# A change to a kernel

A Trainium2 kernel in raw Bass. Each change is traced through the code before it is run; then its result is given, and at the end why.

## The inputs

From the reference program:

~~~python
kernel_name = 'mk_seq_preln_d1_jaxref_r4_7b3357'
~~~

The reference program's inputs, by name, type and shape:

~~~text
L0_attn_x: float32 [16, 512, 512]
L0_attn_Wqkv: float32 [512, 1536]
L0_attn_bqkv: float32 [1536]
L0_attn_Wo: float32 [512, 512]
L0_attn_bo: float32 [512]
L0_ffn_router_w: float32 [32, 512]
L0_ffn_e_bias: float32 [32]
L0_ffn_W_gate: float32 [32, 512, 256]
L0_ffn_W_up: float32 [32, 512, 256]
L0_ffn_W_down: float32 [32, 256, 512]
L0_ffn_shared_gate: float32 [512, 512]
L0_ffn_shared_up: float32 [512, 512]
L0_ffn_shared_down: float32 [512, 512]
~~~

## The kernel

This version passes the check below. Parts that the changes do not touch are left out, as marked.

~~~python
from contextlib import ExitStack
import numpy as np
import concourse.bass as bass
from concourse import mybir
F32 = mybir.dt.float32
F16 = mybir.dt.float16
BF16 = mybir.dt.bfloat16
I32 = mybir.dt.int32
ALU = mybir.AluOpType
ACT = mybir.ActivationFunctionType
AX = mybir.AxisListType
P = 128
BATCH, SEQ, D = 16, 512, 512
TOKENS = BATCH * SEQ
LATE = BATCH - 2
TT = SEQ // P
DK = D // P
# ... lines 18 to 20 left out
SCALE = float(HD) ** -0.5
# ... lines 22 to 28 left out
CS = -(-CAP // P)
CAPP = CS * P
# ... lines 31 to 34 left out
WS = 2.0 ** 6
XS = 2.0 ** 10
AS = 2.0 ** 8
QS = 2.0 ** 5
# ... lines 39 to 47 left out
LOW, HIGH = -3.0e38, 3.0e38
# ... lines 49 to 67 left out
        ends, at = {}, 0
# ... lines 69 to 132 left out
    out, at, rank = [], 0, 0
    whole = not isinstance(i, int)
    for kind, n, pieces, *back in plan_of(i).groups:
        if kind in PROJ:
# ... lines 137 to 153 left out
    at = 2 * n + (kind in ("k", "up")) if kind in ("q", "k", "gate", "up") else n
# ... lines 155 to 164 left out
def need(eng, sem, count):
    if not isinstance(count, int) or count > 0:
        eng.wait_ge(sem, count)
def setup(nc, a, c, begin):
    with ExitStack() as ctx:
        sem = lambda n: ctx.enter_context(nc.semaphore(n))
        zeroed, made = sem("setup_zeroed"), sem("setup_made")
# ... lines 172 to 181 left out
        def _(pool):
            pool.memset(c["ident"][:, :], 0.0)
# ... lines 184 to 186 left out
            pool.memset(c["zeros"][:, :, :], 0.0).then_inc(zeroed, 1)
            pool.wait_ge(zeroed, 1)
            pool.affine_select(out=c["ident"][:, :], in_=c["ident"][:, :], compare_op=ALU.not_equal, fill=1.0,
# ... lines 190 to 196 left out
            pool.iota(c["eoff_i"], pattern=[[CAPP, E]], base=1, channel_multiplier=0)
            pool.iota(c["fill_i"], pattern=[[P, CS], [1, P]], base=TOKENS, channel_multiplier=0).then_inc(made, 1)
            pool.memset(c["ones"][:, :], 1.0)
            pool.memset(c["half"][:, :], -0.5)
# ... lines 201 to 208 left out
        def _(dve):
# ... lines 210 to 212 left out
            empty = c["zeros"][0:E, 0:2, :].rearrange("e a n -> e (a n)")[:, 0:2 * CAPP].rearrange("e (s w) -> e s w", w=2)
            dve.tensor_copy(empty[:, :, 0], c["fill_i"].rearrange("e c p -> e (c p)"))
def weight_of(a, n):
    if n < 3:
        return a["Wqkv"][:, n * D:(n + 1) * D].rearrange("(k p) n -> p k n", p=P)
# ... lines 218 to 222 left out
ROW_SLOT = {slot: hg for hg, slot in enumerate((4, 12, 32, 35))}
# ... lines 224 to 230 left out
        sp.dma_start(raw[name], a[of].rearrange(rows_of, p=P)[e]).then_inc(loaded, 16)
def sequences(nc, a, c, e_, ps, begin, ahead):
    with ExitStack() as ctx:
        sem = lambda n: ctx.enter_context(nc.semaphore(n))
        x2n_stored, slots_scattered = sem("x2n_stored"), sem("slots_scattered")
        xin_loaded = [sem(f"xin_loaded{t}") for t in range(TT)]
        xres_loaded = [sem(f"xres_loaded{t}") for t in range(TT)]
        out_stored = ahead["out_stored"]
        qk_done, gu_done = sem("qk_done"), sem("gu_done")
        done = {"q": qk_done, "k": qk_done, "gate": gu_done, "up": gu_done}
        for n in ("xT", "v", "out", "router", "pos", "down"):
            done[n] = sem(n + "_done")
        x1_ready, gate_used, pos_used = sem("x1_ready"), sem("gate_used"), sem("pos_used")
        xT_ready, v_ready = sem("xT_ready"), sem("v_ready")
        x_rows_hi, x_rows, x_turned = sem("x_rows_hi"), sem("x_rows"), sem("x_turned")
        x2_rows_hi, x2_rows, x2_turned = sem("x2_rows_hi"), sem("x2_rows"), sem("x2_turned")
        qk_read, qk_split = sem("qk_read"), sem("qk_split")
        stacked = [sem(f"stacked{g}") for g in range(2)]
        tanh_ready, glu_ready = sem("tanh_ready"), sem("glu_ready")
        xT_hi, hT_hi, h_ready = sem("xT_hi"), sem("hT_hi"), sem("h_ready")
        s_done, s_read, nm_ready = sem("s_done"), sem("s_read"), sem("nm_ready")
        nm_placed = [sem("nm_placed0"), sem("nm_placed1")]
        st_done, exp_done, tri_done = sem("st_done"), sem("exp_done"), sem("tri_done")
        sums_done, shift_ready, shift_exp, rden_ready = sem("sums_done"), sem("shift_ready"), sem("shift_exp"), sem("rden_ready")
        den_done, den_read, o_done, att_done = sem("den_done"), sem("den_read"), sem("o_done"), sem("att_done")
        inv_ready, inv_stored, inv_spread = sem("inv_ready"), sem("inv_stored"), sem("inv_spread")
        aT_hi, aT_ready = sem("aT_hi"), sem("aT_ready")
        ln1_stats, ln1_normed = sem("ln1_stats"), sem("ln1_normed")
        ln2_stats, ln2_normed = sem("ln2_stats"), sem("ln2_normed")
        rstd1_ready, rstd2_ready = sem("rstd1_ready"), sem("rstd2_ready")
        out_ready, bias_added = sem("out_ready"), sem("bias_added")
        sig_exp, sel_ready, dest_ready = sem("sig_exp"), sem("sel_ready"), sem("dest_ready")
        dve_chain = sem("dve_chain")
        weight_hi, weight_lo, bias_scaled = sem("weight_hi"), sem("weight_lo"), sem("bias_scaled")
        tables_written, direct_loaded = sem("tables_written"), sem("direct_loaded")
        bv_spread, bv_done, bo_ready, rows_made = sem("bv_spread"), sem("bv_done"), sem("bo_ready"), sem("rows_made")
        raw_loaded = begin["raw_loaded"]
        split = [both(c["wqkv"], ALL, ALL, slice(n * D, (n + 1) * D)) for n in range(3)]
        split += [both(c[n], ALL, ALL, ALL) for n in ("wo", "sgT", "suT", "sdT", "rwT")]
        spread = c["att"][:, :].rearrange("p (k m) -> p k m", k=DK)
        block = ctx.enter_context(nc.Block())
        x_v = a["x"].rearrange("b (t p) d -> b p t d", p=P)
        x2n_v = a["x2n"][0:TOKENS, :].rearrange("(b t p) d -> b p t d", b=BATCH, p=P)
        out_v = a["out"][0:TOKENS, :].rearrange("(b t p) d -> b p t d", b=BATCH, p=P)
        def turns(eng, turn):
            for i in range(BATCH + 2):
                turn(i, i % 2, i < BATCH, 0 < i <= BATCH, i >= 2, i + 1 < BATCH)
        def done_wait(eng, kind, m, s):
            eng.wait_ge(done[kind], number(kind, m, s))
        def bank_wait(eng, kind, m, s):
            if kind == "out":
                eng.wait_ge(x1_ready, s * TT + m + 1)
            elif kind == "xT":
                eng.wait_ge(xT_ready, s * TT + m + 1)
            elif kind in ("q", "k"):
                eng.wait_ge(qk_read, number(kind, m, s) * 2)
            elif kind == "v":
                eng.wait_ge(v_ready, s * TT + m + 1)
            elif kind == "router":
                eng.wait_ge(sig_exp, s + 1)
            elif kind == "gate":
                eng.wait_ge(gate_used, s * IB + m + 1)
            elif kind == "up":
                eng.wait_ge(glu_ready, s * IB + m + 1)
            elif kind == "pos":
                eng.wait_ge(pos_used, s + 1)
            elif kind == "down":
# ... lines 298 to 304 left out
        def x_row(t):
            return c["rows_" + ("q", "k")[t // 2]][:, t % 2, :, :].rearrange("p h n -> p (h n)")
        def x2_row(s, t):
            return x_row(t) if s == BATCH - 1 else c["rows_h"][:, t, :, :].rearrange("p h n -> p (h n)")
        def x2_home(s):
            return "xT" if s == LATE else "x2T"
        def residual(s):
            return c["v"][s % 2] if s == LATE else c["xres"]
        def turned(name, t):
            return c[name + "_both"][:, :, :, t * P:(t + 1) * P].rearrange("p h k t -> p (h k) t")
        def stack(eng, name, n, half):
            groups, part = slice(half * SHG, (half + 1) * SHG), {"q": (0, 1, 0), "k": (0, 0, 1)}[name][n]
            for h in range(GH):
                eng.dma_start(c["stack_" + name][n * HD:(n + 1) * HD, groups, h, :],
                              c["split_" + name][part][h * HD:(h + 1) * HD, groups, :]).then_inc(stacked[half], 16)
        @block.sync
        def _(sp):
            def load_residual(i, t, fin):
                if i - 1 == LATE:
                    sp.wait_ge(o_done, (LATE + 1) * HG)
                elif fin:
                    sp.wait_ge(out_stored[t], (min(i - 2, LATE - 1) + 1) * 16)
# ... lines 327 to 350 left out
            def stack_ready(s, half):
                sp.wait_ge(qk_split, s * 2 * HG + (half + 1) * 2 * SHG)
                if not in_first(s):
                    sp.wait_ge(st_done, ((s - 1) * HG + (half + 1) * SHG) * FILLS)
                elif half == 1:
# ... lines 356 to 359 left out
                    for n in range(3):
                        stack(sp, name, n, 0)
            def load_next(i, fin):
                b = i - 2
                if in_first(i):
# ... lines 365 to 372 stand in the diff
                    sp.dma_start(c["xin"][:, t, :], x_v[i + 1][:, t, :]).then_inc(xin_loaded[t], 16)
            def turn_x(s):
                sp.wait_ge(done["v"], s * TT)
                for t in range(TT):
                    sp.wait_ge(x_rows, (s - 1) * TT + t + 1)
                    sp.dma_start(turned("xT", t), x_row(t), transpose=True).then_inc(x_turned, 16)
            def turn_x2(b):
                if b == LATE:
                    sp.wait_ge(done["v"], BATCH * TT)
                else:
                    need(sp, gu_done, min(b, LATE) * 2 * IB)
# ... lines 384 to 389 stand in the diff
                if summed:
                    spread_inverses(i - 1, 0)
                if attn:
                    place_maxima(i - 1, 1)
                if summed:
                    store_inverses(i - 1, 1)
                if fin and not attn:
                    sp.wait_ge(st_done, BATCH * HG * FILLS)
# ... lines 398 to 406 stand in the diff
                    spread_inverses(i - 1, 1)
                if attn:
                    place_maxima(i - 1, 2)
                if proj and not in_first(i):
                    stacks(i)
                if in_first(i):
                    load_next(i, fin)
# ... lines 414 to 429 left out
                if fin and b != LATE:
                    if b > LATE:
                        for t in range(TT):
                            store(LATE, t)
                        sp.wait_ge(slots_scattered, BATCH * TT * TOPK * 16)
# ... lines 435 to 440 left out
                for t in range(1, TT):
                    if proj:
                        stack(sp, "k", t - 1, 1)
                    if attn:
                        load_residual(i, t - 1, fin)
                    if fin and b != LATE:
                        store(b, t)
                if attn:
                    load_residual(i, TT - 1, fin)
# ... lines 450 to 457 left out
            direct = [
                (c["bvT"][:, :], a["bvT"]),
                (c["bo"][:, :], a["bo"].rearrange("(o n) -> o n", o=1).broadcast_to([P, D])),
                (c["ebias"][:, :], a["e_bias"].rearrange("(o n) -> o n", o=1).broadcast_to([P, E])),
            ]
            for to, at in direct:
# ... lines 464 to 472 stand in the diff
        @block.tensor
        def _(pe):
            ident = c["ident"][:, :]
            WEIGHT = {"q": 0, "k": 1, "v": 2, "out": WO, "router": RW, "gate": SG, "up": SU, "down": SD}
            def value_bias():
                pe.wait_ge(bv_spread, DK)
                pe.wait_ge(raw_loaded[WO], 16)
                for k in range(DK):
                    last = pe.matmul(ps["o"][:, :], spread[:, k, :], c["raw"][WO][:, k, :], start=k == 0, stop=k == DK - 1)
                last.then_inc(bv_done, 1)
            def dense(i, slot, groups, before):
                hit = [(n, g) for n, g in enumerate(groups) if g[2] <= slot < g[2] + g[3]]
# ... lines 485 to 494 left out
                if kind == "out":
                    if m == 0:
                        pe.wait_ge(aT_ready, s * HG + k + 1)
                    last = product(pe, bank[:, :], both(c["aT"], ALL, k, blk), both(c["wo"], ALL, k, ALL), k == 0, k == DK - 1)
                elif kind == "xT":
                    pe.wait_ge(ln1_normed, s * TT + m + 1)
                    for j in range(DK):
                        last = pe.transpose(bank[:, j * P:(j + 1) * P], c["xin"][:, m, j * P:(j + 1) * P], ident)
                elif kind in ("q", "k"):
# ... lines 504 to 508 left out
                    off = (kind == "k") * D + m * P
                    last = product(pe, bank[:, :], both(c["wqkv"], ALL, k, slice(off, off + P)), both(c["xT"], ALL, k, ALL), k == 0, k == DK - 1)
                elif kind == "v":
                    last = product(pe, bank[:, :], both(c["xT"], ALL, k, blk), both(c["wqkv"], ALL, k, slice(2 * D, 3 * D)), k == 0, k == DK - 1)
                elif kind == "router":
                    if k == 0:
                        pe.wait_ge(x2_turned, (s + 1) * TT * 16)
                    for j in range(DK):
                        last = product(pe, bank[:, k * E:(k + 1) * E], both(c[x2_home(s)], ALL, j, slice(k * P, (k + 1) * P)),
                                       both(c["rwT"], ALL, j, ALL), j == 0, j == DK - 1)
                elif kind in ("gate", "up"):
                    w = c["sgT"] if kind == "gate" else c["suT"]
                    last = product(pe, bank[:, :], both(w, ALL, k, blk), both(c[x2_home(s)], ALL, k, ALL), k == 0, k == DK - 1)
                elif kind == "pos":
# ... lines 523 to 529 left out
                elif kind == "down":
# ... lines 531 to 535 left out
            def scores(s, hg, f):
# ... lines 537 to 541 left out
                for h, qt, at, cols in S_FILL[f]:
                    last = pe.matmul(bank[:, at:at + cols], c["stack_q"][0:SROWS, hg, h, qt * P:(qt + 1) * P],
                                     c["stack_k"][0:SROWS, hg, h, 0:cols], start=True, stop=True)
                last.then_inc(s_done, 1)
            def scores_T(s, hg, f):
# ... lines 547 to 555 left out
                for h, kt, at, cols in ST_FILL[f]:
                    last = pe.matmul(bank[:, at:at + cols], c["stack_k"][0:SROWS + 1, hg, h, kt * P:(kt + 1) * P],
                                     c["stack_q"][0:SROWS + 1, hg, h, kt * P:kt * P + cols], start=True, stop=True)
# ... lines 559 to 578 left out
            def table_turned():
# ... lines 580 to 582 left out
                for w in range(2):
                    pe.transpose(banks[w][:, 0:nr], e_["split"][:, w, :], ident[0:nr, 0:nr]).then_inc(ahead["table_T"], 1)
                for w in range(2):
                    pe.transpose(banks[2 + w][:, 0:nr], e_["twice"][:, w, :], ident[0:nr, 0:nr]).then_inc(ahead["table_T"], 1)
            def turn(i, par, proj, attn, fin, nxt):
                plan, groups, before = plan_of(i), schedule(i), before_turn(i)
                for slot in range(plan.slots):
# ... lines 590 to 603 left out
                    if i == BATCH + 1 and slot == TABLE_SLOT:
                        table_turned()
            first = before_turn(0)
            for t in range(TT):
                dense(-1, 0, [("xT", t, 0, 1, t % DENSE, 0)], first[0:1] if t >= DENSE else [])
            turns(pe, turn)
        @block.scalar
        def _(act):
            def copies(par, slot, groups):
# ... lines 613 to 617 left out
                if kind == "xT":
                    done_wait(act, kind, m, s)
                    act.activation(c["xT"][0][:, :, m * P:(m + 1) * P], bank[:, :].rearrange("p (k t) -> p k t", k=DK),
                                   ACT.Copy, scale=XS).then_inc(xT_hi, 1)
                elif kind in ("q", "k"):
# ... lines 623 to 629 left out
                    for to in (c["glu"][:, n % 2, :], c["split_" + kind][0][:, m, :]):
                        act.activation(to, bank[:, :], ACT.Identity, bias=c["bqk"][:, f:f + 1],
                                       scale=QS / (XS * WS)).then_inc(qk_read, 1)
                elif kind == "v":
# ... lines 634 to 636 left out
                    act.activation(c["v"][par][:, m, :], bank[:, :], ACT.Copy, scale=1.0 / (XS * WS)).then_inc(v_ready, 1)
                elif kind == "router":
                    done_wait(act, kind, m, s)
                    act.activation(c["sig"][:, :, :].rearrange("p t e -> p (t e)"), bank[:, 0:TT * E], ACT.Exp,
                                   scale=-1.0 / (XS * WS)).then_inc(sig_exp, 1)
                elif kind == "gate":
                    done_wait(act, kind, m, s)
                    if m >= 2 or s > LATE:
                        act.wait_ge(h_ready, s * IB + m - 1)
                    else:
                        act.wait_ge(qk_split, 2 * HG * (min(s + 3, BATCH) if isinstance(s, int) else s + 3))
                    act.activation(c["glu"][:, m % 2, :], bank[:, :], ACT.Tanh, scale=0.5 / (XS * WS)).then_inc(tanh_ready, 1)
                if kind == "up" and m > 0:
                    h_hi(s, m - 1)
            def norm(x, to, mv, rstd, count, normed):
                act.wait_ge(rstd, count * 3)
                act.activation(to, x, ACT.Identity, bias=mv[:, 0:1], scale=mv[:, 1:2]).then_inc(normed, 1)
            def norm1(s, t):
                norm(c["xin"][:, t, :], c["xin"][:, t, :], c["mv1"][:, t, :], rstd1_ready, s * TT + t + 1, ln1_normed)
            def norm2(s, t):
                norm(c["xres"][:, t, :], c["x2n"][:, t, :], c["mv2"][:, t, :], rstd2_ready, s * TT + t + 1, ln2_normed)
            def row_hi(s, t):
# ... lines 659 to 661 left out
                act.activation(x_row(t)[:, 0:D], c["xin"][:, t, :], ACT.Copy, scale=XS).then_inc(x_rows_hi, 1)
            def row2_hi(s, t):
                if t == 0 and s > LATE:
                    for half in range(2):
                        act.wait_ge(stacked[half], BATCH * STACK_DMAS * 16)
                elif t == 0:
                    need(act, done["down"], s * TT)
                act.wait_ge(ln2_normed, s * TT + t + 1)
                act.activation(x2_row(s, t)[:, 0:D], c["x2n"][:, t, :], ACT.Copy, scale=XS).then_inc(x2_rows_hi, 1)
# ... lines 671 to 676 stand in the diff
                n = (s * HG + hg) * FILLS + f
                if f == 0:
                    need(act, o_done, s * HG + hg)
                if f == 0 and 0 < s * HG + hg <= HG:
                    act.wait_ge(den_done, s * HG + hg)
# ... lines 682 to 690 left out
                act.activation(to, at, ACT.Exp, scale=SCALE / (QS * QS)).then_inc(exp_done, 1)
            def sums(s, hg, f):
# ... lines 693 to 696 left out
                for h, qt, at, cols in S_FILL[f]:
                    x, m = c["junk"][:, JUNK_AT[f], at:at + cols], h * TT + qt
                    last = act.activation(x, x, ACT.Exp, scale=-1.0, bias=c["nmax"][:, hg % 2, m:m + 1], accum_out=c["sums"][:, hg % 2, m:m + 1])
# ... lines 700 to 703 left out
            def att_hi(s, hg):
# ... lines 705 to 707 left out
                act.activation(c["aT"][0][:, hg, :], c["att"][:, :], ACT.Copy).then_inc(aT_hi, 1)
            def turn(i, par, proj, attn, fin, nxt):
                plan, groups = plan_of(i), schedule(i)
                for slot in range(plan.slots):
# ... lines 712 to 722 left out
                    if fin and slot in plan.hi2:
                        row2_hi(i - 2, plan.hi2[slot])
                    if fin and slot in plan.last_h:
# ... lines 726 to 741 left out
            def weights_hi(place):
                n = SPLIT_ORDER[place]
                act.wait_ge(raw_loaded[n], 16)
                act.activation(split[n][0], c["raw"][n], ACT.Copy, scale=WS).then_inc(weight_hi, 1)
# ... lines 746 to 750 left out
            for t in range(TT):
                copies(0, 0, [("xT", t, 0, 1, t % DENSE, 0)])
# ... lines 753 to 755 left out
            act.wait_ge(o_done, BATCH * HG)
            act.wait_ge(ahead["w_loaded"][0], 3 * 16)
            for name, _ in WEIGHTS:
                act.activation(ahead["split"][name][0], ahead["raw"][0][name], ACT.Copy, scale=WS).then_inc(ahead["w_hi"], 1)
        @block.vector
        def _(dve):
# ... lines 762 to 773 left out
            flat = lambda t: t[:, :, :].rearrange("p t e -> p (t e)")
            def route_sigmoid(i):
                dve.wait_ge(sig_exp, i - 1)
                left(dve.tensor_scalar_add(flat(c["sig"]), flat(c["sig"]), 1.0))
            def route_scores(i):
                taken()
                left(dve.reciprocal(flat(c["sig"]), flat(c["sig"])))
# ... lines 781 to 784 left out
            def route_pairs(i):
                s4 = flat(c["sc"]).rearrange("p (g e) -> p g e", e=GE)
# ... lines 787 to 817 left out
            def route_mask(i):
                taken()
                for t in range(TT):
                    last = dve.tensor_tensor(c["mval"][:, t, 0:E].rearrange("p (g e) -> p g e", e=GE),
                                             c["sc"][:, t, :].rearrange("p (g e) -> p g e", e=GE),
                                             c["gmask"][:, t, :].unsqueeze(2).broadcast_to([P, NG, GE]), ALU.mult)
# ... lines 824 to 844 left out
            def route_chosen(i):
                taken()
                dve.tensor_tensor(flat(c["wgt"]), flat(c["sig"]), flat(c["sel"]), ALU.mult)
# ... lines 848 to 857 left out
            def route_scaled(i):
                taken()
                link(dve.tensor_scalar_mul(c["wsum"][:, :], c["wsum"][:, :], ROUTE_SCALE / 2 / (HS * WS)))
                left(dve.tensor_tensor(c["wgt"][:, :, :], c["wgt"][:, :, :], c["wsum"][:, :].unsqueeze(2).broadcast_to([P, TT, E]), ALU.mult))
# ... lines 862 to 864 left out
            def dest_keys(s, bank):
                n = TT * E
                dve.scalar_tensor_tensor(flat(c["eout"])[:, 0:n], bank[:, 0:n], float(CAP), flat(c["sel"]), ALU.is_lt, ALU.mult)
# ... lines 868 to 907 left out
            def copies(slot, groups):
# ... lines 909 to 913 left out
                if kind == "out":
# ... lines 915 to 917 left out
                    dve.scalar_tensor_tensor(x1, bank[:, :], 1.0 / (AS * WS), x1, ALU.mult, ALU.add).then_inc(x1_ready, 1)
                    dve.wait_ge(x1_ready, s * TT + m + 1)
                    statistics(x1, c["stats2"][:, m, :], c["mv2"][:, m, :]).then_inc(ln2_stats, 1)
                elif kind == "xT":
                    dve.wait_ge(xT_hi, s * TT + m + 1)
                    cols = slice(m * P, (m + 1) * P)
                    dve.scalar_tensor_tensor(c["xT"][1][:, :, cols], bank[:, :].rearrange("p (k t) -> p k t", k=DK), XS,
                                             c["xT"][0][:, :, cols], ALU.mult, ALU.subtract).then_inc(xT_ready, 1)
                elif kind == "gate":
                    dve.wait_ge(tanh_ready, s * IB + m + 1)
                    glu = c["glu"][:, m % 2, :]
                    dve.scalar_tensor_tensor(glu, glu, 1.0, bank[:, :], ALU.add, ALU.mult).then_inc(gate_used, 1)
                elif kind == "up":
# ... lines 931 to 933 left out
                    dve.scalar_tensor_tensor(glu, bank[:, :], HS / (XS * WS) ** 2, glu, ALU.mult, ALU.mult).then_inc(glu_ready, 1)
                    if m > 0:
                        h_lo(s, m - 1)
                elif kind == "down":
                    done_wait(dve, kind, m, s)
                    x1 = residual(s)[:, m, :]
                    dve.scalar_tensor_tensor(x1, bank[:, :], 0.5 / (HS * WS), x1, ALU.mult, ALU.add).then_inc(out_ready, 1)
            def row_lo(s, t):
                dve.wait_ge(x_rows_hi, (s - 1) * TT + t + 1)
                hi, lo = x_row(t)[:, 0:D], x_row(t)[:, D:2 * D]
                dve.scalar_tensor_tensor(lo, c["xin"][:, t, :], XS, hi, ALU.mult, ALU.subtract).then_inc(x_rows, 1)
            def row2_lo(s, t):
                dve.wait_ge(x2_rows_hi, s * TT + t + 1)
                hi, lo = x2_row(s, t)[:, 0:D], x2_row(s, t)[:, D:2 * D]
                dve.scalar_tensor_tensor(lo, c["x2n"][:, t, :], XS, hi, ALU.mult, ALU.subtract).then_inc(x2_rows, 1)
            def h_lo(s, m):
                dve.wait_ge(hT_hi, s * IB + m + 1)
                dve.tensor_tensor(c["hT"][1][:, m, :], c["glu"][:, m % 2, :], c["hT"][0][:, m, :], ALU.subtract).then_inc(h_ready, 1)
            def maxima(s, hg, f):
# ... lines 953 to 956 left out
                for h, qt, at, cols in S_FILL[f]:
                    last = dve.tensor_tensor_reduce(
                        out=c["junk"][:, JUNK_AT[f], at:at + cols], in0=ps["scores"][f % 2][:, at:at + cols], in1=c["maskrow"][:, SEQ - cols:SEQ],
                        scale=-SCALE / (QS * QS), scalar=HIGH, op0=ALU.add, op1=ALU.min,
                        accum_out=c["nmax"][:, hg % 2, h * TT + qt:h * TT + qt + 1])
                last.then_inc(s_read, 1)
            def maxima_T(s, hg):
# ... lines 964 to 971 left out
                dve.scalar_tensor_tensor(shift, c["nm16"][:, :], KAPPA, nmax[:, 0:GH * TT], ALU.mult, ALU.subtract).then_inc(shift_ready, 1)
            def inverses(s, hg):
# ... lines 974 to 976 left out
                link(dve.tensor_tensor(c["shift"][:, hg % 2, :], c["shift"][:, hg % 2, :], c["sums"][:, hg % 2, :], ALU.mult))
# ... lines 978 to 982 left out
            def divide(s, hg):
# ... lines 984 to 993 left out
                dve.scalar_tensor_tensor(c["att"][:, :], ps["o"][:, :], AS, c["att"][:, :], ALU.mult, ALU.mult).then_inc(att_done, 1)
            def normalise(s, hg):
                dve.wait_ge(o_done, s * HG + hg + 1)
                dve.wait_ge(inv_spread, ((s - 1) * HG + hg + 1) * 16)
                dve.scalar_tensor_tensor(c["att"][:, :], ps["o"][:, :], AS, c["att"][:, :], ALU.mult, ALU.mult).then_inc(att_done, 1)
            def att_lo(s, hg):
                dve.wait_ge(aT_hi, s * HG + hg + 1)
                dve.tensor_tensor(c["aT"][1][:, hg, :], c["att"][:, :], c["aT"][0][:, hg, :], ALU.subtract).then_inc(aT_ready, 1)
            def table_split():
# ... lines 1003 to 1006 left out
                dve.tensor_scalar(e_["twice"][:, 0, 0:LASTC], pairs_v[:, 0:LASTC, 0], 2.0, None, ALU.mult).then_inc(ahead["table_split"], 1)
                dve.tensor_scalar(e_["twice"][:, 0, LASTC:P], pairs_v[:, 0:LASTC, 0], 2.0, 1.0, ALU.mult, ALU.add).then_inc(ahead["table_split"], 1)
# ... lines 1009 to 1017 left out
                dve.tensor_copy(e_["at"][:, :], banks[0][:, 0:E * CS]).then_inc(table_ready, 1)
# ... lines 1019 to 1022 left out
                dve.tensor_copy(e_["at"][:, last], banks[2][:, last]).then_inc(table_ready, 1)
                dve.tensor_copy(e_["w"][:, last], banks[3][:, last]).then_inc(table_ready, 1)
            def turn(i, par, proj, attn, fin, nxt):
# ... lines 1026 to 1028 left out
                for slot in range(plan.slots):
# ... lines 1030 to 1046 left out
                    if i == BATCH + 1 and slot == TABLE_SLOT:
                        table_split()
                    copies(slot, groups)
                    if i == BATCH + 1 and slot == TABLE_SLOT:
# ... lines 1051 to 1053 left out
                    if fin and slot in plan.last_h:
                        h_lo(i - 2 - plan.last_h[slot], IB - 1)
                    if fin and slot >= plan.route_from:
# ... lines 1057 to 1071 left out
                    if fin and slot in plan.lo2:
                        row2_lo(i - 2, plan.lo2[slot])
                chain["turn"] += chain["links"]
            def first_steps(slot):
                if slot - 1 in SPLIT_SLOT:
                    weights_lo(SPLIT_SLOT[slot - 1])
                if slot == BV_SPREAD:
                    dve.wait_ge(direct_loaded, 16 * 3)
                    for k in range(DK):
# ... lines 1081 to 1088 left out
            def weights_lo(place):
                n = SPLIT_ORDER[place]
                dve.wait_ge(weight_hi, place + 1)
                dve.scalar_tensor_tensor(split[n][1], c["raw"][n], WS, split[n][0], ALU.mult, ALU.subtract).then_inc(weight_lo, 1)
# ... lines 1093 to 1097 left out
            for t in range(TT):
                copies(0, [("xT", t, 0, 1, t % DENSE, 0)])
# ... lines 1100 to 1103 left out
            for n, (name, _) in enumerate(WEIGHTS):
                dve.wait_ge(ahead["w_hi"], n + 1)
                dve.scalar_tensor_tensor(ahead["split"][name][1], ahead["raw"][0][name], WS, ahead["split"][name][0],
                                         ALU.mult, ALU.subtract).then_inc(ahead["w_ready"], 1)
        @block.gpsimd
        def _(pool):
            def scales(mv, rstd, count):
                pool.tensor_scalar(mv[:, 1:2], mv[:, 1:2], EPS, None, ALU.add).then_inc(rstd, 1)
                pool.wait_ge(rstd, count * 3 - 2)
                pool.tensor_tensor(mv[:, 1:2], mv[:, 1:2], c["half"][:, :], ALU.pow).then_inc(rstd, 1)
                pool.wait_ge(rstd, count * 3 - 1)
                pool.tensor_scalar(mv[:, 0:1], mv[:, 0:1], mv[:, 1:2], -1.0, ALU.mult, ALU.mult).then_inc(rstd, 1)
            def scales1(s, t):
                pool.wait_ge(ln1_stats, s * TT + t + 1)
                scales(c["mv1"][:, t, :], rstd1_ready, s * TT + t + 1)
            def scales2(s, t):
                pool.wait_ge(ln2_stats, s * TT + t + 1)
                scales(c["mv2"][:, t, :], rstd2_ready, s * TT + t + 1)
# ... lines 1122 to 1128 stand in the diff
            def qk_lo(s, kind, m):
                n = 2 * m + (kind == "k")
                pool.wait_ge(qk_read, (s * 2 * HG + n + 1) * 2)
                hi, lo = both(c["split_" + kind], ALL, m, ALL)
                pool.tensor_tensor(lo, c["glu"][:, n % 2, :], hi, ALU.subtract).then_inc(qk_split, 1)
# ... lines 1134 to 1153 left out
            def turn(i, par, proj, attn, fin, nxt):
                plan = plan_of(i)
                for slot in range(plan.slots):
                    if fin and slot in plan.bias:
# ... lines 1158 to 1162 left out
                    if fin and slot in plan.scale2:
                        scales2(i - 2, plan.scale2[slot])
                    if fin and slot in plan.ln2:
# ... lines 1166 to 1169 left out
                        m, n = plan.scatter[slot]
                        scatter(i - 3 + m, n)
            for t in range(TT):
                scales1(0, t)
            turns(pool, turn)
# ... lines 1175 to 1181 stand in the diff
                pool.indirect_dma_start(
                    out=e_["xg"][0][0:r, ch, :], out_offset=None, in_=a["x2n"],
                    in_offset=bass.IndirectOffsetOnAxis(ap=e_["gidx"][0][0:r, ch:ch + 1], axis=0)).then_inc(ahead["gathered"][0], 16)
def experts(nc, a, e_, ps, ahead):
    with ExitStack() as ctx:
        sem = lambda n: ctx.enter_context(nc.semaphore(n))
# ... lines 1188 to 1194 stand in the diff
        block = ctx.enter_context(nc.Block())
        rows = lambda ch: P if ch < CS - 1 else LASTC
        out_halves = a["out"].rearrange("t (h d) -> (t h) d", h=2)
        arrived = lambda e, q, n: (e + 2 - q) * (n * 8)
        def experts_of(eng, expert):
# ... lines 1200 to 1210 left out
        def _(pool):
            def gather(e, q):
                pool.wait_ge(gidx_ready, e + 1)
                for ch in range(CS):
                    r = rows(ch)
                    pool.indirect_dma_start(
                        out=e_["xg"][q][0:r, ch, :], out_offset=None, in_=a["x2n"],
                        in_offset=bass.IndirectOffsetOnAxis(ap=e_["gidx"][q][0:r, ch:ch + 1], axis=0)).then_inc(gathered[q], 16)
            gather(1, 1)
            pool.wait_ge(xT_done, CS)
            gather(2, 0)
            def expert(e, q, more):
                if more == 3:
                    pool.wait_ge(xT_done, (e + 2) * CS)
                    gather(e + 3, 1 - q)
                if is_first(e, 1):
                    for t in range(TT):
                        pool.wait_ge(ahead["out_stored"][t], 16 * BATCH)
# ... lines 1229 to 1231 left out
                for ch in range(CS):
                    pool.wait_ge(y_ready, e * CS + ch + 1)
                    to, of = (a["out"], e_["y"][q][:, ch, :]) if ch < CS - 1 else (out_halves, e_["y"][q][:, ch, 0:D // 2])
                    pool.indirect_dma_start(
                        out=to, out_offset=bass.IndirectOffsetOnAxis(ap=e_["sidx"][q][:, ch:ch + 1], axis=0),
# ... lines 1237 to 1239 left out
        @block.tensor
        def _(pe):
            T_BANK = (ps["dense"][2], ps["scores"][1], ps["scores"][0])
            Y_BANK = (ps["dense"][0], ps["dense"][1], ps["o"])
            def transposes(e, q, ch):
# ... lines 1245 to 1258 stand in the diff
                    for n, w in enumerate(("wg", "wu")):
                        if j == 0:
                            pe.wait_ge(w_ready, e * 3 + n + 1)
                        for k in range(DK):
                            last = product(pe, ps["scores"][2 * j + n][:, 0:CAP], both(e_[w][q], ALL, k, slice(j * P, (j + 1) * P)),
                                           both(e_["xT"][q], ALL, k, ALL), k == 0, k == DK - 1)
# ... lines 1265 to 1272 left out
                for j in range(JB):
                    pe.wait_ge(h_ready, e * JB + j + 1)
                    for ch in range(CS - 1):
                        if j == 0 and not is_first(e, 1):
                            pe.wait_ge(y_ready, (e - 1) * CS + ch + 1)
                        last = product(pe, Y_BANK[ch][:, :], both(e_["hT"], ALL, j, slice(ch * P, (ch + 1) * P)), both(e_["wd"][q], ALL, j, ALL),
# ... lines 1279 to 1283 left out
                for j in range(JB):
                    h, w = both(e_["hT"], ALL, j, slice((CS - 1) * P, CAP)), both(e_["wd"][q], ALL, j, ALL)
                    for n, (hh, ww) in enumerate(((h[0], w[0]), (h[0], w[1]), (h[1], w[0]))):
                        for half in range(2):
                            last = pe.matmul(Y_BANK[CS - 1][half * LASTC:(half + 1) * LASTC, 0:D // 2], hh, ww[:, half * (D // 2):(half + 1) * (D // 2)],
# ... lines 1289 to 1292 left out
        def _(act):
            T_BANK = (ps["dense"][2], ps["scores"][1], ps["scores"][0])
            Y_BANK = (ps["dense"][0], ps["dense"][1], ps["o"])
            def weights_hi(e, q, n):
# ... lines 1297 to 1299 left out
                if not is_first(e, 2):
                    if n == 0:
                        act.wait_ge(gu_done, (e - 1) * 2 * JB)
                    elif n == 2:
                        act.wait_ge(y_done, (e - 1) * CS)
                act.activation(e_[name][q][0], e_["raw_" + name][q], ACT.Copy, scale=WS).then_inc(w_hi, 1)
# ... lines 1306 to 1313 stand in the diff
            def hidden(e, j):
                act.wait_ge(glu_ready, e * 2 * JB + 2 * j + 2)
                act.activation(e_["hT"][0][:, j, :], e_["glu"][:, j, :], ACT.Copy, scale=HS / (XS * WS) ** 2).then_inc(h_hi, 1)
            for ch in range(CS):
                copies(0, 0, ch)
            def expert(e, q, more):
# ... lines 1320 to 1336 left out
                for ch in range(CS):
                    act.wait_ge(y_done, e * CS + ch + 1)
                    cols = D if rows(ch) == P else D // 2
                    act.activation(e_["y"][q][:, ch, 0:cols], Y_BANK[ch][:, 0:cols], ACT.Copy, scale=e_["wcol"][q][:, ch:ch + 1]).then_inc(y_ready, 1)
            experts_of(act, expert)
        @block.vector
        def _(dve):
# ... lines 1344 to 1348 left out
            T_BANK = (ps["dense"][2], ps["scores"][1], ps["scores"][0])
            def weights_lo(e, q, n):
                name = WEIGHTS[n][0]
                dve.wait_ge(w_hi, e * 3 + n + 1)
                dve.scalar_tensor_tensor(e_[name][q][1], e_["raw_" + name][q], WS, e_[name][q][0],
                                         ALU.mult, ALU.subtract).then_inc(w_ready, 1)
# ... lines 1355 to 1362 stand in the diff
                dve.scalar_tensor_tensor(glu, glu, 1.0, ps["scores"][2 * j][:, 0:CAP], ALU.add, ALU.mult).then_inc(glu_ready, 1)
                dve.wait_ge(gu_done, e * 2 * JB + 2 * j + 2)
                dve.wait_ge(glu_ready, e * 2 * JB + 2 * j + 1)
                dve.tensor_tensor(glu, glu, ps["scores"][2 * j + 1][:, 0:CAP], ALU.mult).then_inc(glu_ready, 1)
            def hidden(e, j):
# ... lines 1368 to 1373 stand in the diff
            dve.wait_ge(gathered[0], arrived(0, 0, CS))
            rows_from(2, 0)
            def expert(e, q, more):
                if not is_first(e, 2):
                    dve.wait_ge(y_added, (e - 1) * CS * 16)
# ... lines 1379 to 1396 left out
def transformer_block(nc, a):
    with ExitStack() as ctx:
        def pb(name):
            return ctx.enter_context(nc.psum_tensor(name, [P, 512], F32))
        ps = {"scores": [pb(f"scores{n}") for n in range(2)], "scores_T": [pb(f"scores_T{n}") for n in range(2)],
              "o": pb("o_ps"), "dense": [pb(f"dense{n}") for n in range(DENSE)]}
        ident = ctx.enter_context(nc.sbuf_tensor("ident", [P, P], F32))
        stacked = {n: ctx.enter_context(nc.sbuf_tensor("stack_" + n, [P, HG, GH, SEQ], F16)) for n in ("q", "k")}
        probs = ctx.enter_context(nc.sbuf_tensor("probs", [P, GH, PROBS], F32))
        SHAPES = (("wg", DK, IE), ("wu", DK, IE), ("wd", JB, D))
        ahead = {"w_hi": ctx.enter_context(nc.semaphore("w_hi")), "w_ready": ctx.enter_context(nc.semaphore("w_ready")),
                 "w_loaded": [ctx.enter_context(nc.semaphore(f"w_loaded{q}")) for q in range(2)], "raw": [], "split": {}}
        for n in ("q", "k"):
            flat = stacked[n][:, :, :, :].rearrange("p g h n -> p (g h n)").bitcast(F32)
            ahead["raw"].append({w: flat[:, at * 1024:(at + 1) * 1024].rearrange("p (k n) -> p k n", k=k) for at, (w, k, _) in enumerate(SHAPES)})
        flat = probs[:, :, :].rearrange("p h n -> p (h n)").bitcast(F16)
        for at, (w, k, _) in enumerate(SHAPES):
            ahead["split"][w] = [flat[:, (2 * at + half) * 1024:(2 * at + half + 1) * 1024].rearrange("p (k n) -> p k n", k=k) for half in range(2)]
# ... lines 1415 to 1419 left out
        wqkv = [ctx.enter_context(nc.sbuf_tensor("wqkv_" + h, [P, DK, 3 * D], F16)) for h in ("hi", "lo")]
        xres = ctx.enter_context(nc.sbuf_tensor("xres", [P, 4, 512], F32))
        e_ = {n: ctx.enter_context(nc.sbuf_tensor(n, [nr, 2 * P], F32)) for n in ("table", "table_both", "table_twice")}
        for n in ("split", "twice"):
            e_[n] = e_[{"split": "table_both", "twice": "table_twice"}[n]][:, :].rearrange("r (w s) -> r w s", w=2)
# ... lines 1425 to 1432 stand in the diff
            c = {"ident": ident}
            begin = {"bias_loaded": first.enter_context(nc.semaphore("bias_loaded"))}
            for n, count in (("x0_loaded", TT), ("raw_loaded", 8)):
                begin[n] = [first.enter_context(nc.semaphore(f"{n}{t}")) for t in range(count)]
            def pair(name, shape):
                return sb(name + "_hi", shape, F16), sb(name + "_lo", shape, F16)
            c["wqkv"] = wqkv
            c["rwT"] = pair("rwT", [P, DK, E])
            for n in ("wo", "sgT", "suT", "sdT", "aT"):
                c[n] = pair(n, [P, 4, 512])
            for n in ("xT", "x2T"):
                c[n + "_both"] = sb(n, [P, 2, DK, SEQ], F16)
                c[n] = [c[n + "_both"][:, half, :, :] for half in range(2)]
            c["rows_h"] = sb("hT", [P, TT, 2, D], F16)
            c["hT"] = [c["rows_h"][:, :, half, :] for half in range(2)]
            for n in ("q", "k"):
                c["rows_" + n] = sb("split_" + n, [P, HG, 2, SEQ], F16)
                c["split_" + n] = [c["rows_" + n][:, :, half, :] for half in range(2)]
                c["stack_" + n] = stacked[n]
            for n in ("v0", "v1", "x2n"):
                c[n] = sb(n, [P, 4, 512])
            c["xres"] = xres
            c["v"], c["xin"] = [c["v0"], c["v1"]], c["x2n"]
# ... lines 1456 to 1458 left out
            c["nmax"], c["nmF"], c["nmT"] = sb("nmax", [P, 2, 32]), sb("nmF", [P, 32]), sb("nmT", [P, 2, 32], F16)
            c["nm16"], c["shift"], c["sums"] = sb("nm16", [P, GH * TT], F16), sb("shift", [P, 2, GH * TT]), sb("sums", [P, 2, GH * TT])
# ... lines 1461 to 1463 left out
            c["bvT"], c["bo"], c["maskrow"] = sb("bvT", [P, DK]), sb("bo", [P, D]), sb("maskrow", [P, SEQ], BF16)
            c["ebias"], c["eoff"] = sb("ebias", [P, E]), sb("eoff", [P, E])
            c["carried"] = sb("carried", [P, E], F16)
            c["ones"], c["ones16"], c["before"] = sb("ones", [P, P]), sb("ones16", [P, P], F16), sb("before", [P, P], F16)
            c["half"] = sb("half", [P, 1])
# ... lines 1469 to 1472 left out
            c["sel"] = sb("sel", [P, TT, E], F16)
# ... lines 1474 to 1485 left out
            c["fill_i"] = c["xres"][0:E, 3, 0:CAPP].bitcast(I32).rearrange("e (c p) -> e c p", p=P)
# ... lines 1487 to 1489 left out
            q_raw, k_raw, v_raw, o_raw, d_raw = [x.rearrange("p (k n) -> p k n", k=DK) for x in halved]
            c["raw"] = [q_raw, k_raw, v_raw, o_raw, c["xres"][:, :, :], c["v1"][:, :, :], d_raw,
                        c["denT"][:, 0:DK * E].rearrange("p (k e) -> p k e", k=DK)]
            c["zeros"] = c["xres"]
            setup(nc, a, c, begin)
            sequences(nc, a, c, e_, ps, begin, ahead)
        with ExitStack() as second:
            def sb2(name, shape, dt=F32):
                return second.enter_context(nc.sbuf_tensor(name, shape, dt))
            ps["scores"] = [*ps["scores"], *ps["scores_T"]]
            e_ |= {"ident": ident, "xT": [[sb2(f"ex_xT{q}_{h}", [P, DK, CAP], F16) for h in ("hi", "lo")] for q in range(2)],
                  "hT": [sb2(f"ex_hT_{h}", [P, JB, CAP], F16) for h in ("hi", "lo")],
                  "glu": sb2("ex_glu", [P, JB, CAP])}
            for n, k, cols in SHAPES:
                e_["raw_" + n] = [ahead["raw"][q][n] for q in range(2)]
                e_[n] = [ahead["split"][n], [sb2(f"ex_{n}1_{h}", [P, k, cols], F16)[:, :, :] for h in ("hi", "lo")]]
            for n, shape, dt in (("y", [P, CS, D], F32), ("sidx", [P, CS], I32), ("wcol", [P, CS], F32)):
# ... lines 1507 to 1512 left out
def kernel(**inputs):
# ... lines 1514 to 1517 left out
    for short, name in _INS.items():
        of = np.asarray(inputs[name])
        arrays[f"in_{short}"] = np.ascontiguousarray(of.T if short.endswith("T") else of)
    arrays["in_bqkT"] = np.ascontiguousarray(np.asarray(inputs["L0_attn_bqkv"])[0:2 * D].reshape(2 * HG, P).T)
    arrays["in_bvT"] = np.ascontiguousarray(np.asarray(inputs["L0_attn_bqkv"])[2 * D:].reshape(DK, P).T)
# ... lines 1523 to 1529 stand in the diff
    r = _run(nc, [arrays], core_ids=[0])
    return np.asarray(r.results[0]["out_0"])[:TOKENS].reshape(BATCH, SEQ, D)
~~~

## The check

Each version is built for the chip and then run in the instruction-level simulator with its race detector on. The run must end, and the outputs must be finite and agree with the reference within bounds. A version can fail by a data race, a semaphore race, a deadlock, NaN or inf, wrong values, a read of memory that it has not written, or a refusal by the build. The simulator fills memory that was never written with NaN and refuses most reads of bytes that still belong to an earlier tile.

## Change 1, to the kernel above

~~~diff
--- before.py
+++ after.py
@@ -365,8 +365,6 @@
                     sp.wait_ge(done["xT"], TT)
                 else:
                     sp.wait_ge(x_rows, i * TT)
-                if fin:
-                    sp.wait_ge(x2n_stored, (b + 1) * 16)
                 for t in range(TT):
                     if fin:
                         sp.wait_ge(x2_rows, b * TT + t + 1)
@@ -384,6 +382,14 @@
                 for t in range(TT):
                     sp.wait_ge(x2_rows, b * TT + t + 1)
                     sp.dma_start(turned(x2_home(b), t), x2_row(b, t), transpose=True).then_inc(x2_turned, 16)
+            def store_rows(b):
+                sp.wait_ge(x2_rows, (b + 1) * TT)
+                if b > LATE:
+                    for n, name in enumerate(("q", "k")):
+                        sp.dma_start(x2n_v[b][:, 2 * n:2 * n + 2, :],
+                                     c["rows_" + name][:, 0:2, :, :].rearrange("p t h n -> p t (h n)")).then_inc(x2n_stored, 16)
+                else:
+                    sp.dma_start(x2n_v[b], c["rows_h"][:, :, :, :].rearrange("p t h n -> p t (h n)")).then_inc(x2n_stored, 16)
             def turn(i, par, proj, attn, fin, nxt):
                 b = i - 2
                 summed = attn and not in_first(i - 1)
@@ -398,9 +404,8 @@
                     for e in range(2):
                         load_expert(sp, a, ahead["raw"][e], e, ahead["w_loaded"][e])
                 if fin:
-                    sp.wait_ge(ln2_normed, (b + 1) * TT)
-                    sp.dma_start(x2n_v[b], c["x2n"][:, :, :]).then_inc(x2n_stored, 16)
                     turn_x2(b)
+                    store_rows(b)
                 if nxt and not in_first(i):
                     load_next(i, fin)
                 if summed:
@@ -464,9 +469,9 @@
                 sp.dma_start(to, at).then_inc(direct_loaded, 16)
             sp.dma_start(a["slots"].rearrange("(e s) w -> e (s w)", e=E),
                          c["zeros"][0:E, 0:2, :].rearrange("e a n -> e (a n)")[:, 0:2 * CAPP]).then_inc(tables_written, 16)
-            for name in ("x2n", "out"):
+            for name, zeros in (("x2n", c["zeros"][:, 2, :].bitcast(F16)), ("out", c["zeros"][:, 2, :])):
                 for n in range(CS):
-                    sp.dma_start(a[name][TOKENS + n * P:TOKENS + (n + 1) * P, :], c["zeros"][:, 2, :]).then_inc(tables_written, 16)
+                    sp.dma_start(a[name][TOKENS + n * P:TOKENS + (n + 1) * P, :], zeros).then_inc(tables_written, 16)
             sp.wait_ge(tables_written, 16 * (1 + 2 * CS))
             load_raw(SG)
             turns(sp, turn)
@@ -671,6 +676,8 @@
             def h_hi(s, m):
                 if m == 0 and s > LATE:
                     act.wait_ge(done["down"], s * TT)
+                elif m == 0:
+                    act.wait_ge(x2n_stored, (s + 1) * 16)
                 act.wait_ge(glu_ready, s * IB + m + 1)
                 act.activation(c["hT"][0][:, m, :], c["glu"][:, m % 2, :], ACT.Copy).then_inc(hT_hi, 1)
             def exp(s, hg, f):
@@ -1122,7 +1129,6 @@
             def norm2(s, t):
                 pool.wait_ge(rstd2_ready, (s * TT + t + 1) * 3)
                 if t == 0 and s >= LATE:
-                    pool.wait_ge(x2n_stored, s * 16)
                     pool.wait_ge(x2_rows, s * TT)
                 pool.tensor_scalar(c["x2n"][:, t, :], residual(s)[:, t, :], c["mv2"][:, t, 1:2], c["mv2"][:, t, 0:1],
                                    ALU.mult, ALU.add).then_inc(ln2_normed, 1)
@@ -1175,7 +1181,7 @@
             for n in range(TT * TOPK):
                 scatter(BATCH - 1, n)
             pool.wait_ge(slots_scattered, BATCH * TT * TOPK * 16)
-            pool.wait_ge(x2n_stored, 16 * BATCH)
+            pool.wait_ge(x2n_stored, 16 * (BATCH + 1))
             pool.wait_ge(ahead["gidx_ready"], 1)
             for ch in range(CS):
                 r = P if ch < CS - 1 else LASTC
@@ -1188,7 +1194,7 @@
         table_ready, gidx_ready, gathered = ahead["table_ready"], ahead["gidx_ready"], ahead["gathered"]
         sidx_ready, wcol_ready = sem("sidx_ready"), sem("wcol_ready")
         w_loaded, w_hi, w_ready = ahead["w_loaded"], ahead["w_hi"], ahead["w_ready"]
-        xT_done, xT_hi, xT_copied = sem("ex_xT_done"), sem("ex_xT_hi"), sem("ex_xT_copied")
+        xT_done, xT_hi, xT_lo, ident_ready = sem("ex_xT_done"), sem("ex_xT_hi"), sem("ex_xT_lo"), sem("ident_ready")
         gu_done, tanh_ready, glu_ready = sem("ex_gu_done"), sem("ex_tanh_ready"), sem("ex_glu_ready")
         h_hi, h_ready = sem("ex_h_hi"), sem("ex_h_ready")
         y_done, y_ready, y_added = sem("y_done"), sem("y_ready"), sem("y_added")
@@ -1245,14 +1251,18 @@
                 r = rows(ch)
                 if ch == 0:
                     pe.wait_ge(gathered[q], arrived(e, q, CS))
-                for k in range(DK):
-                    last = pe.transpose(T_BANK[ch][:, k * P:k * P + r], e_["xg"][q][0:r, ch, k:D:DK], e_["ident"][0:r, 0:r])
+                bank = T_BANK[ch][:, :].bitcast(F16)
+                for half in range(2):
+                    for k in range(DK):
+                        at = half * D + k * P
+                        last = pe.transpose(bank[:, at:at + r], e_["xg"][q][0:r, ch, half * D + k:(half + 1) * D:DK], e_["ident16"][0:r, 0:r])
                 last.then_inc(xT_done, 1)
             pe.wait_ge(table_ready, 5)
+            pe.wait_ge(ident_ready, 1)
             for ch in range(CS):
                 transposes(0, 0, ch)
             def expert(e, q, more):
-                pe.wait_ge(xT_copied, (e + 1) * CS)
+                pe.wait_ge(xT_lo, (e + 1) * CS)
                 if not is_first(e, 1):
                     pe.wait_ge(glu_ready, e * 2 * JB)
                 for j in range(JB):
@@ -1306,8 +1316,8 @@
             def copies(e, q, ch):
                 r = rows(ch)
                 act.wait_ge(xT_done, e * CS + ch + 1)
-                act.activation(e_["xT"][q][0][:, :, ch * P:ch * P + r], T_BANK[ch][:, :].rearrange("p (k t) -> p k t", k=DK)[:, :, 0:r],
-                               ACT.Copy, scale=XS).then_inc(xT_hi, 1)
+                turned = T_BANK[ch][:, :].bitcast(F16)[:, 0:D].rearrange("p (k t) -> p k t", k=DK)
+                act.activation(e_["xT"][q][0][:, :, ch * P:ch * P + r], turned[:, :, 0:r], ACT.Copy).then_inc(xT_hi, 1)
             def tanh(e, j):
                 act.wait_ge(gu_done, e * 2 * JB + 2 * j + 1)
                 act.activation(e_["glu"][:, j, :], ps["scores"][2 * j][:, 0:CAP], ACT.Tanh, scale=0.5 / (XS * WS)).then_inc(tanh_ready, 1)
@@ -1355,8 +1365,8 @@
             def copies(e, q, ch):
                 r, cols = rows(ch), slice(ch * P, ch * P + rows(ch))
                 dve.wait_ge(xT_hi, e * CS + ch + 1)
-                dve.scalar_tensor_tensor(e_["xT"][q][1][:, :, cols], T_BANK[ch][:, :].rearrange("p (k t) -> p k t", k=DK)[:, :, 0:r], XS,
-                                         e_["xT"][q][0][:, :, cols], ALU.mult, ALU.subtract).then_inc(xT_copied, 1)
+                turned = T_BANK[ch][:, :].bitcast(F16)[:, D:2 * D].rearrange("p (k t) -> p k t", k=DK)
+                dve.tensor_copy(e_["xT"][q][1][:, :, cols], turned[:, :, 0:r]).then_inc(xT_lo, 1)
             def gated(e, j):
                 glu = e_["glu"][:, j, :]
                 dve.wait_ge(tanh_ready, e * JB + j + 1)
@@ -1368,6 +1378,7 @@
                 dve.wait_ge(h_hi, e * JB + j + 1)
                 dve.scalar_tensor_tensor(e_["hT"][1][:, j, :], e_["glu"][:, j, :], HS / (XS * WS) ** 2, e_["hT"][0][:, j, :],
                                          ALU.mult, ALU.subtract).then_inc(h_ready, 1)
+            dve.tensor_copy(e_["ident16"], e_["ident"][:, :]).then_inc(ident_ready, 1)
             for ch in range(CS):
                 copies(0, 0, ch)
             dve.wait_ge(table_ready, 5)
@@ -1425,8 +1436,9 @@
         for n, dt in (("tok", I32), ("at", I32), ("w", F32)):
             e_[n] = ctx.enter_context(nc.sbuf_tensor("slot_" + n, [P, nr], dt))
         e_["gidx"] = [ctx.enter_context(nc.sbuf_tensor(f"ex_gidx{q}", [P, CS], I32)) for q in range(2)]
-        flat = wqkv[0][:, :, :].rearrange("p k n -> p (k n)").bitcast(F32)
-        e_["xg"] = [flat[:, q * CS * D:(q + 1) * CS * D].rearrange("p (c d) -> p c d", c=CS) for q in range(2)]
+        flat = wqkv[0][:, :, :].rearrange("p k n -> p (k n)")
+        e_["xg"] = [flat[:, q * CS * 2 * D:(q + 1) * CS * 2 * D].rearrange("p (c d) -> p c d", c=CS) for q in range(2)]
+        e_["ident16"] = wqkv[1][:, 0, 0:P]
         with ExitStack() as first:
             def sb(name, shape, dt=F32):
                 return first.enter_context(nc.sbuf_tensor(name, shape, dt))
@@ -1523,7 +1535,7 @@
     for short in (*_INS, "bqkT", "bvT"):
         a[short] = nc.dram_tensor(f"in_{short}", arrays[f"in_{short}"].shape, F32, kind="ExternalInput").ap()
     a["out"] = nc.dram_tensor("out_0", (TOKENS + CAPP, D), F32, kind="ExternalOutput").ap()
-    a["x2n"] = nc.dram_tensor("x2n_dram", (TOKENS + CAPP, D), F32, kind="Internal").ap()
+    a["x2n"] = nc.dram_tensor("x2n_dram", (TOKENS + CAPP, 2 * D), F16, kind="Internal").ap()
     a["inverses"] = nc.dram_tensor("inverses_dram", (HG, GH * SEQ), F32, kind="Internal").ap()
     a["slots"] = nc.dram_tensor("slots_dram", (SLOTS, 2), F32, kind="Internal").ap()
     transformer_block(nc, a)
~~~

### Trace

1. The diff, hunk by hunk.
 - `load_next` drops the `x2n_stored` wait.
 - New `store_rows(b)` sends `rows_h`, or `rows_q`/`rows_k` for the last sequence, to `x2n_v`.
 - `turn` replaces the fp32 store and its `ln2_normed` wait with `turn_x2(b)` then `store_rows(b)`.
 - The DRAM tail rows of `x2n` are zeroed through an F16 bitcast.
 - `h_hi` gains a wait on `x2n_stored`.
 - Pool `norm2` loses its `x2n_stored` wait.
 - The final pool wait becomes `16 * (BATCH + 1)`.
 - Expert semaphores: `xT_copied` becomes `xT_lo`, and `ident_ready` is new.
 - PE transposes become F16 into F16 views of `T_BANK`; the `copies` on ACT and DVE read those views.
 - DVE writes `ident16`.
 - `xg` becomes F16 over `wqkv[0]`, and `ident16` lies in `wqkv[1]`.
 - `x2n` DRAM becomes `(TOKENS + CAPP, 2 * D)` F16.

2. Removed waits around `c["x2n"]`, which is also `xin`. Its SP reader, the old store, is gone. The remaining readers are `row2_hi` on ACT and `row2_lo` on DVE. `load_next` still has `sp.wait_ge(x2_rows, b * TT + t + 1)` for each t. `x2_rows` comes from `row2_lo`, which waited for `x2_rows_hi`, so both reads of tile t precede the load. At b=0, t=0 the count is 1; at b=12, the last load (i=14), the counts are 49 to 52. The reads are covered.

3. Pool `norm2` for s=14 waits `x2_rows` 56 and for s=15 waits 60, so all four tiles of the previous sequence are read. For s below 14 the removed line never ran. No other printed reader of `c["x2n"]` needs the old store's completion.

4. Does `store_rows` read finished rows? `sp.wait_ge(x2_rows, (b + 1) * TT)`: 4 for b=0, 32 for b=7, 64 for b=15. `x2_row` picks `x_row(t)` only for `s == BATCH - 1`, that is 15, and `b > LATE` is b > 14: the same case. `x_row(t)` is `rows_q` for t=0,1 and `rows_k` for t=2,3, at index t%2. The store sends `[:, 0:2]` of q to tokens 0:2 and of k to 2:4. Both sides are [128, 2, 1024] F16. In the other case `[:, :, :, :]` gives [128, 4, 1024] against `x2n_v[b]`. No cast occurs, so the SP queue is legal.

5. Can `rows_h` be overwritten while the store reads it? It aliases `hT`. The first overwrite in s is `h_hi(s, 0)`, now behind `x2n_stored` at `(s + 1) * 16`: 16 for s=0, 240 for s=14. `h_lo` waits for `hT_hi`, so it follows. For s below 14, `row2_hi(s+1)` is later on ACT and also needs `down`. For s=15 the store is from q/k rows; `h_hi(15,0)` writes `hT` after `done["down"]` at 60, and the store of 14 already finished before `h_hi(14,0)`. No printed writer touches q/k rows after `row2_lo(15)`. This closes on the new `elif`.

6. Can mixed increments meet a wait on `x2n_stored`? The Trainium skill's DMA page warns that two DMAs in flight on one semaphore can fill a count early. Store b+1 is issued only after `x2_rows` of b+1, which needs `row2_hi(b+1)` on ACT. ACT runs that in turn b+3, after `h_hi(b,0)` in turn b+2, so store b has fully landed. The two DMAs of b=15 overlap, but the only later wait is the total: 15*16 + 32 = 272 = 16*17, matching the pool. No partial count is used.

7. Is there a new cycle? ACT in `h_hi(s,0)` waits for SP to pass `turn_x2(s)` and store. Gate and up of s already need `x2_turned` from `turn_x2(s)`, and `store_rows` adds only a wait that `turn_x2` has just met. Nothing in the store needs ACT to progress. No cycle forms.

8. The pad rows: `c["zeros"][:, 2, :].bitcast(F16)` turns 512 fp32 into 1024 F16 per partition, matching [128, 1024] of `a["x2n"]`. Zero bits stay zero. `tables_written` still gets 1 + 2*CS DMAs.

9. Expert buffers. Three banks in `T_BANK` and the use of `CS - 1` give CS=3. `wqkv[0]` holds 4*1536 = 6144 F16. Each `xg` takes 3*1024 = 3072, so the two end exactly at 6144, on the same bytes as before. A gathered row is 1024 F16, equal to the DRAM row. `ident16` occupies the low weight tensor, disjoint from `xg`. Its writer is in the experts block, after the sequences block, and the printed lines of the experts name no other use of `wqkv[1]`. `dve.tensor_copy` increments `ident_ready` and PE waits 1 before its first transpose.

10. Transposes. Operand, identity and output are all F16; the skill's PSUM page lets a transpose write the input dtype. Columns `half * D + k * P` reach 512+384+128 = 1024, exactly one 2 KiB bank. The same page warns of pairwise word writes: starts are multiples of 128, and r is 128 or `LASTC`. `LASTC` serves as an output partition start in `half * LASTC`, so an odd value is not plausible; even then the extra half-word would fall before the next k block. Input `half*D + k:(half+1)*D:DK` gives 128 columns, features 4j+k, the old order. Nothing accumulates here, so cleared bits do no harm.

11. Copies. ACT reads F16 columns 0:512 and DVE 512:1024; both may read any dtype from PSUM. They share a bank, but DVE waits `xT_hi` at `e * CS + ch + 1`, so no collision occurs between the two reads. PE waits `xT_lo` at `(e + 1) * CS` before using `scores[0]`, `scores[1]` or `xT`: 3 for e=0, 6 for e=1. Any use of the old name in an omitted line would appear in the diff as changed only if renamed; all printed uses are renamed.

12. Values. Rows already hold F16(x·XS) and the residue x·XS − hi, exactly what the expert copies formed. The scale is removed from ACT and from DVE, so it is applied once. The later constants in XS stay right.

13. Last look at the gather: the pool waits 272 before the first gather, and the later gathers follow in the next block. The riskiest new access is the asynchronous store reading `rows_h` while ACT turns to writing `hT`; the `act.wait_ge(x2n_stored, (s + 1) * 16)` line closes it. No fault was found; the forecast is a pass, with some residue for omitted lines.

Verdict before the run: it passes the check (chance of passing: 87 in 100).

### Result

The version passed the check.

## Why change 1 passed

A near version failed with a data race:

~~~text
PsumBankConflict: PSUM bank conflict (core 0): Activation READ(dense2) and the earlier DVE READ(dense2) both use PSUM bank 7, partitions 0-31, and nothing orders them: the earlier instruction is DVE instruction #4403 and engine Activation is only synchronized with DVE instructions through #4402.
Prior Instruction I-34333 : DVE TensorCopy wait:S[ex_xT_done]>=1 out=[dt.float16@ex_xT0_lo_set:[[1280, 128], [320, 4], [1, 128]]] in=[dt.float16@dense2_set+512:[[1024, 128], [1, 512]]]  update:S[ex_xT_lo]++1
[cut]
~~~

From that version to this one:

~~~diff
--- before.py
+++ after.py
@@ -1263,5 +1263,4 @@
                 transposes(0, 0, ch)
             def expert(e, q, more):
-                pe.wait_ge(xT_hi, (e + 1) * CS)
                 pe.wait_ge(xT_lo, (e + 1) * CS)
                 if not is_first(e, 1):
@@ -1366,5 +1365,5 @@
             def copies(e, q, ch):
                 r, cols = rows(ch), slice(ch * P, ch * P + rows(ch))
-                dve.wait_ge(xT_done, e * CS + ch + 1)
+                dve.wait_ge(xT_hi, e * CS + ch + 1)
                 turned = T_BANK[ch][:, :].bitcast(F16)[:, D:2 * D].rearrange("p (k t) -> p k t", k=DK)
                 dve.tensor_copy(e_["xT"][q][1][:, :, cols], turned[:, :, 0:r]).then_inc(xT_lo, 1)
~~~

The place most easily broken is the expert `copies` pair. Both halves of a transposed chunk now lie in one bank of `T_BANK[ch]`: ACT reads F16 columns 0:512 and DVE reads 512:1024. The columns are disjoint, but the Trainium skill's PSUM page says a collision goes by bank and 32-partition quadrant, and that a ScalarE read against a VectorE read collides too.

`dve.wait_ge(xT_hi, e * CS + ch + 1)` keeps the two apart. ACT increments `xT_hi` when its copy completes, so DVE starts on that bank afterwards. The kernel before the change held the same wait, because DVE needed the high part as an operand. With `tensor_copy` that data dependency is gone, and between the two copies only the bank rule needs the wait.

The near version waited on `xT_done` instead. PE's completion then released both engines, and the checker named `dense2`, bank 7, with DVE's `TensorCopy` from `dense2_set+512` and `wait:S[ex_xT_done]>=1`. Two reads were enough for the conflict.

With the wait in place, `xT_lo` at `(e + 1) * CS` also implies that ACT's copies are finished, so `pe.wait_ge(xT_lo, (e + 1) * CS)` covers both readers before PE goes on. On the chip: not run.

The trace in hindsight. The forecast was right. Step 11 decided it: it names the shared bank and the `xT_hi` wait. Step 13 instead ranks the `rows_h` store as riskiest.

Step 6 is unproved at b=14: "after `h_hi(b,0)` in turn b+2" rests on left-out schedule lines. For b=15, `row2_hi` waits for `stacked` in place of `done["down"]`, and `turn_x2` needs `gu_done` only at `min(b, LATE) * 2 * IB`, 14 sequences' worth, so `h_hi(14, 0)` may come later. Whether stores 14 and 15 can then overlap on `x2n_stored` at the 240 wait is not shown; the pass reports no race in the simulator and settles nothing for the chip.

Step 10 guessed that `LASTC` is even; the message's row step of 320 gives 320 − 256 = 64. Step 11 guessed about the old name `xT_copied`; the build settles it.

To carry over. When a change packs the inputs of an ACT copy and a DVE copy into one PSUM bank, check that a completion wait orders the two reads, even when their columns are disjoint and no data passes between them.
